# A change to a kernel

A Trainium2 kernel in raw Bass. Each change is traced through the code before it is run; then its result is given, and at the end why.

## The inputs

From the reference program:

~~~python
kernel_name = 'mk_flamingo_gated_d4_seqx_r8_c46f9c'
~~~

The reference program's inputs, by name, type and shape:

~~~text
x: float32 [8, 256, 128]
ctx_1024: float32 [8, 256, 128]
mask_BxS2_ik0: int32 [8, 256]
g_xattn: float32 [4]
g_ffn: float32 [4]
L0_xattn_Wq: float32 [128, 128]
L0_xattn_bq: float32 [128]
L0_xattn_Wk: float32 [128, 128]
L0_xattn_bk: float32 [128]
L0_xattn_Wv: float32 [128, 128]
L0_xattn_bv: float32 [128]
L0_xattn_Wo: float32 [128, 128]
L0_xattn_bo: float32 [128]
L0_ffn_base_w: float32 [128, 128]
L0_ffn_base_b: float32 [128]
L0_ffn_lora_A: float32 [8, 128, 16]
L0_ffn_lora_B: float32 [8, 16, 128]
L0_ffn_router_w: float32 [8, 128]
L0_ffn_router_b: float32 [8]
L1_xattn_Wq: float32 [128, 128]
L1_xattn_Wk: float32 [128, 128]
L1_xattn_Wv: float32 [128, 128]
L1_xattn_bv: float32 [128]
L1_xattn_Wo: float32 [128, 128]
L1_xattn_bo: float32 [128]
L1_ffn_router_w: float32 [64, 128]
L1_ffn_e_bias: float32 [64]
L1_ffn_Wg: float32 [64, 128, 64]
L1_ffn_Wu: float32 [64, 128, 64]
L1_ffn_Wd: float32 [64, 64, 128]
L1_ffn_SWg: float32 [128, 128]
L1_ffn_SWu: float32 [128, 128]
L1_ffn_SWd: float32 [128, 128]
L2_xattn_w_q: float32 [128, 128]
L2_xattn_w_k: float32 [128, 128]
L2_xattn_w_v: float32 [128, 128]
L2_xattn_w_o: float32 [128, 128]
L2_ffn_router_w: float32 [128, 14]
L2_ffn_w1: float32 [14, 128, 256]
L2_ffn_b1: float32 [14, 256]
L2_ffn_w2: float32 [14, 256, 128]
L2_ffn_b2: float32 [14, 128]
L3_xattn_Wq: float32 [128, 128]
L3_xattn_Wk: float32 [128, 128]
L3_xattn_Wv: float32 [128, 128]
L3_xattn_Wo: float32 [128, 128]
L3_xattn_bq: float32 [128]
L3_xattn_bk: float32 [128]
L3_xattn_bv: float32 [128]
L3_xattn_bo: float32 [128]
L3_ffn_q_w: float32 [128, 128]
L3_ffn_q_b: float32 [128]
L3_ffn_k_w: float32 [128, 64]
L3_ffn_k_b: float32 [64]
L3_ffn_v_w: float32 [128, 64]
L3_ffn_v_b: float32 [64]
L3_ffn_o_w: float32 [128, 128]
L3_ffn_o_b: float32 [128]
L3_ffn_router_w: float32 [128, 8]
L3_ffn_router_b: float32 [8]
L3_ffn_w1: float32 [8, 128, 256]
L3_ffn_b1: float32 [8, 256]
L3_ffn_w2: float32 [8, 256, 128]
L3_ffn_b2: float32 [8, 128]
~~~

## The kernel

This version passes the check below. Parts that the changes do not touch are left out, as marked.

~~~python
from contextlib import ExitStack
import concourse.bass as bass
from concourse import mybir
F32 = mybir.dt.float32
F16 = mybir.dt.float16
BF16 = mybir.dt.bfloat16
I32 = mybir.dt.int32
ACT = mybir.ActivationFunctionType
ALU = mybir.AluOpType
AX = mybir.AxisListType
P = 128
B, S, D = 8, 256, 128
T = B * S
NT = T // P
CH = 512
NC = T // CH
H, DH = 16, 8
EPS = 1e-5
BIG = float(2.0 ** 100)
HALF = 32768.0
NPAIR = B * H // 2
NUNIT = NPAIR // 4
LEAD = 11
WARM = (512, 256)
VW = DH + 1
ATT = [
# ... lines 27 to 32 left out
MOE = [
# ... lines 34 to 53 left out
W_N = n
# ... lines 55 to 66 left out
C_N = C_OFF["zero"] + 4
# ... lines 68 to 75 left out
R_N = n
SEL_OFF = {0: 0, 1: 128, 2: 128 + 32 * 128, 3: 128 + 32 * 128 + 14 * 128}
SEL_N = 128 * (1 + 32 + 14 + 8)
WF = 3 * 33 * 128
SPLIT = {0: (1, 7, 528, 0), 1: (1, 0, 495, 9 * 528), 2: (2, 5, 652, 0), 3: (3, 8, 256, 0), 4: (3, 0, 128, 8 * 256)}
def build(nc, dr, out):
    with ExitStack() as ctx:
        def sb(name, shape, dt=F32):
            return ctx.enter_context(nc.sbuf_tensor(name, shape, dt))
        def sem(name):
            return ctx.enter_context(nc.semaphore(name))
        ps = ctx.enter_context(nc.psum_tensor("ps", [P, 8, CH], F32))
# ... lines 88 to 107 left out
        V = sb("V", [P, NT, H, VW])
# ... lines 109 to 117 left out
        Ks = sb("Ks", [P, 4, 4, S], F16)
# ... lines 119 to 131 left out
        rt = work[:, 0:4096].rearrange("p (r t e) -> p r t e", r=4, t=NT)
        coef = work[:, 4224:5248].bitcast(F16).rearrange("p (t e) -> p t e", t=NT)
        hid = work[:, 0:2048].rearrange("p (r k c) -> p r k c", r=2, k=2)
        hparts = work[:, 2048:4096].bitcast(F16).rearrange("p (r k c) -> p r k c", r=4, k=2)
        yT = work[:, 4096:4608]
        scrQ = nc.dram_tensor("scrQ", [4, 32, 4, T], F16, kind="Internal").ap()
        scrK = nc.dram_tensor("scrK", [4, 32, 4, T], F16, kind="Internal").ap()
        scrC = nc.dram_tensor("scrC", [64, T], F32, kind="Internal").ap()
# ... lines 140 to 147 left out
        sem = StageSemaphores(nc)
# ... lines 149 to 161 left out
            def _(sp):
                sp.dma_start(out.rearrange("b (t p) d -> p (b t) d", p=P),
                             x[:].rearrange("p (t d) -> p t d", d=D)).then_inc(s_out, 16)
                sp.wait_ge(s_out, 16)
class StageSemaphores:
    COUNT = 44
    def __init__(self, nc):
        free = sorted(nc.free_semaphores)
        self.nc, self.turn, self.open, self.used = nc, 0, [], 0
        self.first = []
        for n in free:
            if all(n + i in free for i in range(2 * self.COUNT)):
                self.first = [n, n + self.COUNT]
                break
    def next_stage(self):
        for s in self.open:
            self.nc.release_semaphore(s)
        last = range(self.first[self.turn], self.first[self.turn] + self.COUNT)
        self.open, self.used, self.turn = [], 0, 1 - self.turn
        return last
    def __call__(self, name):
        assert self.used < self.COUNT
        s = self.nc.alloc_semaphore(name=name, num=self.first[self.turn] + self.used)
        self.used += 1
        self.open.append(s)
        return s
def bc(ap, shape):
    return ap.to_broadcast(shape)
def setup_stage(nc, st, dr, sem):
# ... lines 191 to 200 left out
    with nc.Block() as block:
        @block.sync
        def _(sp):
            sp.dma_start(ao[:].rearrange("p (t d) -> p t d", d=D),
                         dr["ctx"].rearrange("b (t p) d -> p (b t) d", p=P)).then_inc(s_ctx, 16)
            sp.dma_start(ident[:], dr["ident"]).then_inc(s_ctx, 16)
            with nc.allow_non_contiguous_dma(reason="one mask value a descriptor, 2048 of them once"):
                sp.dma_start(qmaski, dr["mask"].rearrange("b (t p) -> p (b t)", p=P)).then_inc(s_in, 16)
            sp.dma_start(x[:].rearrange("p (t d) -> p t d", d=D),
                         dr["x"].rearrange("b (t p) d -> p (b t) d", p=P)).then_inc(s_in, 16)
            sp.dma_start(wp[:], dr["wpack"]).then_inc(s_in, 16)
            sp.dma_start(cols[:], dr["cols"]).then_inc(s_in, 16)
            sp.dma_start(rows[:], dr["rows"].partition_broadcast(P)).then_inc(s_in, 16)
            sp.dma_start(b2[:], dr["b2"].rearrange("a e d -> e a d")).then_inc(s_in, 16)
            sp.dma_start(maski, dr["mask"].rearrange("b s -> (b s)").partition_broadcast(P)).then_inc(s_in, 16)
            sp.wait_ge(s_qrows, 1)
            sp.wait_ge(s_krows, 1)
            for i in range(4):
                sp.dma_start(st["scrQ"][i, 24:32].rearrange("r a t -> (r a) t"), st["coefT"][0:32]).then_inc(s_const, 16)
                sp.dma_start(st["scrK"][i, 25:32].rearrange("r a t -> (r a) t"), st["krows"]).then_inc(s_const, 16)
            sp.wait_ge(s_const, 128)
        @block.tensor
        def _(pe):
            pe.wait_ge(s_ctx, 32)
            for c in range(NC):
                for k in range(4):
                    t = 4 * c + k
                    ins = pe.transpose(ps[:, c, k * P:(k + 1) * P], ao[:, t * D:(t + 1) * D], ident[:])
                ins.then_inc(s_t, 1)
        @block.gpsimd
        def _(pool):
            pool.memset(st["krows"], -HALF).then_inc(s_krows, 1)
            pool.memset(st["mx"][:], 0.0)
            pool.memset(st["V"][:], 1.0)
            pool.wait_ge(s_mask, 256)
            pool.wait_ge(s_scaled, 1)
            pool.tensor_tensor(st["place"][:], st["placef"][:, 0], st["placef"][:, 1], ALU.add)
        @block.scalar
        def _(act):
            for i in range(4):
                r = slice(32 * i, 32 * i + 32)
                for odd in range(2):
                    act.dma_start(st["maskf"][r, odd], dr["causal"].rearrange(
                        "(c r two) m k -> two r c m k", c=2, two=2)[odd]).then_inc(s_mask, 16)
                    act.dma_start(st["placef"][r, odd], dr["ident"].rearrange(
                        "(c r two) k -> two r c k", c=2, two=2)[odd]).then_inc(s_mask, 16)
            for c in range(NC):
                act.wait_ge(s_t, c + 1)
                act.copy(ctxT[:, c * CH:(c + 1) * CH], ps[:, c, :])
            act.wait_ge(s_in, 112)
            act.activation(st["gate"][:], rows[:, R_OFF["g"]:R_OFF["g"] + 8], ACT.Tanh)
        @block.vector
        def _(dve):
            dve.memset(st["neghalf"][:], -0.5)
            dve.memset(st["coefT"][:], 0.0)
            dve.drain()
            dve.memset(st["coefT"][0:4, :], HALF).then_inc(s_qrows, 1)
            dve.wait_ge(s_ctx, 32)
            dve.tensor_copy(st["identh"][:], ident[:])
            dve.wait_ge(s_in, 112)
            dve.tensor_copy(st["b2h"][:, 0], b2[:])
            dve.drain()
            dve.tensor_tensor(st["b2h"][:, 1], b2[:], st["b2h"][:, 0], ALU.subtract)
            dve.tensor_scalar(st["keep"][:], maski, 0.0, None, ALU.not_equal)
            dve.tensor_scalar(st["qkeep"][:], qmaski, 0.0, None, ALU.not_equal)
            dve.wait_ge(s_mask, 256)
            even, odd = st["maskf"][:, 0], st["maskf"][:, 1]
            dve.tensor_scalar(odd, odd, float(2.0 ** -20), None, ALU.mult)
            dve.tensor_scalar(st["placef"][:, 0], st["placef"][:, 0], float(2.0 ** 40), None, ALU.mult)
            dve.tensor_scalar(st["placef"][:, 1], st["placef"][:, 1], float(2.0 ** -40), None,
                              ALU.mult).then_inc(s_scaled, 1)
            dve.drain()
            for kind in range(3):
                dve.scalar_tensor_tensor(st["maskq"][:, :, kind, :], even[:, :, 2 - kind, :], 1.0 / BIG,
                                         odd[:, :, 2 - kind, :], ALU.mult, ALU.add)
# ... lines 276 to 289 left out
def norm_vector(nc, st, dve, s_rstd, s_xn):
    dve.drain()
    dve.wait_ge(s_rstd, 1)
    for t in range(NT):
        tile = slice(t * D, (t + 1) * D)
        ins = dve.tensor_scalar(st["xn"][:, tile], st["x"][:, tile], st["mom"][:, 4, t:t + 1],
                                st["rstd"][:, t:t + 1], ALU.subtract, ALU.mult)
        if t % 4 == 3:
            ins.then_inc(s_xn, 1)
def norm_pool(nc, st, pool, s_var, s_rstd):
    pool.wait_ge(s_var, 1)
    pool.tensor_tensor(st["rstd"][:], st["mom"][:, 5, :], st["neghalf"][:], ALU.pow).then_inc(s_rstd, 1)
def norm_tensor(nc, st, pe, s_xn, s_xt, bank0):
    for c in range(NC):
        pe.wait_ge(s_xn, c + 1)
        for k in range(4):
            t = 4 * c + k
            ins = pe.transpose(st["ps"][:, bank0 + c, k * P:(k + 1) * P], st["xn"][:, t * D:(t + 1) * D],
                               st["ident"][:])
        ins.then_inc(s_xt, 1)
def norm_scalar(nc, st, act, s_xt, s_xc, bank0):
    for c in range(NC):
        act.wait_ge(s_xt, c + 1)
        act.copy(st["xnT"][:, c * CH:(c + 1) * CH], st["ps"][:, bank0 + c, :]).then_inc(s_xc, 1)
def norm_stage(nc, st, sem, tag):
    ended = sem.next_stage()
# ... lines 316 to 318 left out
        def _(dve):
            norm_statistics(nc, st, dve, s_var)
            norm_vector(nc, st, dve, s_rstd, s_xn)
        @block.gpsimd
        def _(pool):
            pool.sem_clear(ended)
            norm_pool(nc, st, pool, s_var, s_rstd)
        @block.tensor
        def _(pe):
            norm_tensor(nc, st, pe, s_xn, s_xt, 4)
        @block.scalar
        def _(act):
            norm_scalar(nc, st, act, s_xt, s_xc, 4)
def load_batch(st, queue, b, loaded):
    for dst, src in ((st["Qs"], st["scrQ"]), (st["Ks"], st["scrK"])):
        queue.dma_start(dst[:, b % 4], src[:, :, :, b * S:(b + 1) * S].rearrange("i r a t -> (i r) a t")).then_inc(
            loaded, 16)
def load_experts(nc, st, sp, l, dr):
    for i, k in enumerate(("wg", "wu", "wd") if l == 1 else ("w1", "w2")):
        n = MOE[l]["cols"]
        sp.dma_start(st["wf"][:, i * n:(i + 1) * n], dr[f"L{l}_{k}"]).then_inc(st["wsem"][l], 16)
def turn_step(u):
    return LEAD + 4 * u + 8
def out_step(c):
    return NPAIR + 4 * c if c < 3 else turn_step(NUNIT - 1) + 1
# ... lines 344 to 358 left out
ROWS_AT, TURN_AT, OUT_AT = ring_places()
STEPS = out_step(3) + 2
def attention_stage(nc, st, sem, a, dr):
# ... lines 362 to 367 left out
    Qs, Ks, prob, ao, outT, rsum, xnT = (st[k] for k in ("Qs", "Ks", "prob", "ao", "outT", "rsum", "xnT"))
# ... lines 369 to 373 left out
    NB = 3 if causal else 2
    BW = 128 if causal else 256
    W1 = NB * BW
    PIECES = 4 if causal else 2
    SKEW = PIECES // 2
    OB = 7
    IT = 2 * NC
# ... lines 381 to 391 left out
    scored = [sem(f"a{a}_scored{k}") for k in range(2)]
    exped, weighted, taken = sem(f"a{a}_exped"), sem(f"a{a}_weighted"), sem(f"a{a}_taken")
    turned = sem(f"a{a}_turned")
    o_turned, o_copied, o_projected = (sem(f"o{a}_{k}") for k in ("turned", "copied", "projected"))
    layer, first_unit, cut, origin = SPLIT[a]
    wsem = st["wsem"][layer]
    def w(k):
        o = W_OFF[k, a]
        return wp[:, o:o + D]
    def bias_of(i):
        o = C_OFF["kq"[i // NC], a]
        return cols[:, o:o + 1]
    def by_pool(i):
        return masked and i < NC
    def wait_low(eng, i):
        if by_pool(i):
            eng.wait_ge(low_masked, i + 1)
        else:
            eng.wait_ge(low, i + 1 - (NC if masked else 0))
    def blocks(bank):
        return ps[:, bank, 0:W1].rearrange("p (n w) -> p n w", n=NB)
    with nc.Block() as block:
        @block.tensor
        def _(pe):
            def project(i):
                c = i % NC
                if i >= NC and not own:
                    pe.wait_ge(s_xc, c + 1)
                elif i >= NC:
                    wait_low(pe, c)
                data = src if i < NC else xnT
                pe.matmul(ps[:, c, :], w("kq"[i // NC]), data[:, c * CH:(c + 1) * CH],
                          start=True, stop=True).then_inc(projected, 1)
            def project_values(c):
                for k in range(4):
                    t = 4 * c + k
                    ins = pe.matmul(ps[:, 4 + c, k * P:(k + 1) * P], src[:, t * P:(t + 1) * P], w("v"),
                                    start=True, stop=True)
                ins.then_inc(v_projected, 1)
# ... lines 431 to 454 left out
            def where(n, i):
                head = 2 * (n % 8) + i
                return n // 8 % 4, head // 4, slice(32 * (head % 4), 32 * (head % 4) + 32)
            def row_piece(n, i, j):
# ... lines 459 to 461 left out
                if j == 0:
                    ins = pe.matmul(M[:, 0:BW], q[:, 0:128], k[:, 0:BW], start=True, stop=False)
                elif j == 1:
                    ins = pe.matmul(M[:, BW:BW + 256], q[:, 128:256], k[:, 0:256], start=False, stop=not causal)
                else:
# ... lines 467 to 473 left out
            def score_piece(m, i, j):
# ... lines 475 to 477 left out
                if j == 0:
                    ins = pe.matmul(M[:, 0:256], k[:, 0:128], q[:, 0:256], start=True, stop=False)
                elif j == 1:
                    ins = pe.matmul(M[:, 256:W1], k[:, 128:256], q[:, 512 - W1:256], start=False, stop=not causal)
                else:
                    c = j - 2
                    to = blocks(bank)[:, 0:3:2, 64 * c:64 * c + 64]
                    at = place[r, c:c + 1, 64 * c:64 * c + 64]
                    if causal == "strict" and c == 0:
                        pe.matmul(to[:, 0], maskq[r, c, 0, :], at[:, 0], start=False, stop=False)
                        ins = pe.matmul(to[:, 1], maskq[r, c, 1, :], at[:, 0], start=False, stop=False)
# ... lines 489 to 493 left out
            def keep_warm(n):
                if n == 0:
                    pe.wait_ge(v_copied, NC)
                for width in WARM:
                    pe.matmul(ps[:, OB, 0:width], place[0:32, 0, :], keep[0:32, 0:width], start=True, stop=True)
            def values(k):
                b, at = k // 4, k % 4
                pe.wait_ge(exped, 4 * k + 4)
                if k > 0 and k % 2 == 0:
                    pe.wait_ge(taken, k // 2)
                for kt in range(2):
                    first = 128 * kt if causal else 0
                    for j in range(4):
                        ins = pe.matmul(ps[32 * j:32 * j + VW, OB, 256 * (k % 2) + first:256 * (k % 2) + 256],
                                        V[:, 2 * b + kt, 4 * at + j, :],
                                        prob[:, (4 * k + j) % 8, 256 * kt:256 * kt + 256 - first],
                                        start=(kt == 0), stop=(kt == 1))
                        if kt == 1:
                            ins.then_inc(weighted, 1)
            def turn_sums(u):
                item = TURN_AT[u]
                pe.wait_ge(taken, u + 1)
                pe.wait_ge(rows_read, item - 1)
                for c in range(4):
                    at = 256 * (c % 2) + 128 * (c // 2)
                    ins = pe.transpose(ps[:, 2 * (item % 2), 128 * c:128 * c + 128], outT[:, u % 2, at:at + 128], ident[:])
                ins.then_inc(turned, 1)
            def turn_output(c):
                item = OUT_AT[c]
                pe.wait_ge(rows_read, max(item - 1, TURN_AT[4 * c + 3] + 1))
                for k in range(4):
                    t = 4 * c + k
                    ins = pe.transpose(ps[:, 2 * (item % 2), k * P:(k + 1) * P], ao[:, t * D:(t + 1) * D], ident[:])
                ins.then_inc(o_turned, 1)
            def project_output(c):
                bank = 2 * (OUT_AT[c] % 2) + 1
                pe.wait_ge(o_copied, c + 1)
                if own:
                    ins = pe.matmul(ps[:, bank, :], w("o"), aoT, start=True, stop=True)
                else:
                    for k in range(4):
                        ins = pe.matmul(ps[:, bank, k * P:(k + 1) * P], aoT[:, k * P:(k + 1) * P], w("o"),
                                        start=True, stop=True)
                ins.then_inc(o_projected, 1)
            for n in range(STEPS):
# ... lines 539 to 553 left out
                for j in range(PIECES + SKEW):
                    if j == SKEW and 1 <= m < NPAIR:
                        pe.wait_ge(exped, 2 * m - 1)
                    for i in range(2):
                        if 0 <= m < NPAIR and 0 <= j - SKEW * i < PIECES:
                            score_piece(m, i, j - SKEW * i)
                    for i in range(2):
                        if n < NPAIR and j < PIECES:
                            row_piece(n, i, j)
                if n < LEAD:
                    keep_warm(n)
                if m >= 3 and m % 2 == 1 and (m - 3) // 2 < NPAIR // 2:
                    values((m - 3) // 2)
                for u in range(NUNIT):
# ... lines 568 to 575 left out
        def _(act):
            def take_high(i):
                if i >= 4:
                    act.wait_ge(written[i % 4], 48)
                if by_pool(i):
                    act.wait_ge(kept, i + 1)
                    act.copy(parts[:, i % 4, 0, :], kf[:, i, :]).then_inc(high, 1)
                else:
                    act.wait_ge(projected, i + 1)
                    act.activation(parts[:, i % 4, 0, :], ps[:, i % NC, :], ACT.Identity, bias=bias_of(i),
                                   scale=1.0).then_inc(high, 1)
            def copy_normed(c):
                if own:
                    return
                act.wait_ge(s_xt, c + 1)
                act.copy(xnT[:, c * CH:(c + 1) * CH], ps[:, c, :]).then_inc(s_xc, 1)
            def take(u):
                act.wait_ge(weighted, 8 * u + 8)
                if u >= 2:
                    act.wait_ge(turned, u - 1)
                act.copy(outT[:, u % 2, :], ps[:, OB, :]).then_inc(taken, 1)
            for i in range(NC):
                take_high(i)
            copy_normed(0)
            copy_normed(1)
            take_high(NC)
            copy_normed(2)
            take_high(NC + 1)
            copy_normed(3)
            take_high(NC + 2)
            take_high(NC + 3)
            for k in range(4):
                act.wait_ge(written[k], 96)
            for m in range(NPAIR):
                if m == 0 and first_unit > 0:
                    load_experts(nc, st, act, layer, dr)
                for i in range(2):
                    g = 2 * m + i
                    act.wait_ge(scored[i], m + 1)
                    if g >= 8 and g % 4 == 0:
                        act.wait_ge(weighted, g - 4)
                    act.activation(prob[:, g % 8, 0:W1], ps[:, 4 + g % 3, 0:W1], ACT.Exp,
                                   scale=float(att["dk"]) ** -0.5).then_inc(exped, 1)
                if m >= 5 and m % 4 == 1:
                    take((m - 5) // 4)
            take(NUNIT - 1)
        @block.vector
        def _(dve):
            def keep_keys(i):
                dve.wait_ge(projected, i + 1)
                dve.scalar_tensor_tensor(kf[:, i, :], ps[:, i, :], bias_of(i), keep[:, i * CH:(i + 1) * CH],
                                         ALU.add, ALU.mult).then_inc(kept, 1)
            def take_low(i):
                dve.wait_ge(high, i + 1)
                dve.scalar_tensor_tensor(parts[:, i % 4, 1, :], ps[:, i % NC, :], bias_of(i), parts[:, i % 4, 0, :],
                                         ALU.add, ALU.subtract).then_inc(low, 1)
            def add_value_bias(c):
                dve.wait_ge(v_projected, c + 1)
                dve.tensor_tensor(
                    V[:, 4 * c:4 * c + 4, :, 0:DH],
                    ps[:, 4 + c, :].rearrange("p (t h d) -> p t h d", t=4, h=H),
                    bc(rows[:, R_OFF["v", a]:R_OFF["v", a] + D].rearrange("p (o h d) -> p o h d", o=1, h=H),
                       [P, 4, H, DH]), ALU.add).then_inc(v_copied, 1)
# ... lines 639 to 654 left out
            def turn_maxima(u):
                dve.wait_ge(max_ready, u + 1)
                if u >= 2:
                    dve.wait_ge(max_in[u % 2], 64 * (u // 2))
                dve.transpose(mxT[:, u % 2].rearrange("p n r -> p (n r)"),
                              mx[:, u % 2].rearrange("p n r -> p (n r)")).then_inc(max_turned, 1)
# ... lines 661 to 671 left out
            def copy_turned(c):
                dve.wait_ge(o_turned, c + 1)
                dve.tensor_copy(aoT, ps[:, 2 * (OUT_AT[c] % 2), :]).then_inc(o_copied, 1)
# ... lines 675 to 696 left out
            for n in range(STEPS):
                if n < NPAIR:
                    b0 = 2 * (ROWS_AT[n] % 2)
                    dve.wait_ge(rows_done, 2 * n + 2)
                    dve.tensor_reduce(bmax[:, n // 4 % 2, 2 * (n % 4):2 * (n % 4) + 2, 0:NB],
                                      ps[:, b0:b0 + 2, 0:W1].rearrange("p i (n w) -> p i n w", n=NB), AX.X,
                                      ALU.max).then_inc(rows_read, 1)
                if causal and n < NPAIR and n % 4 == 3:
                    bm = bmax[:, n // 4 % 2]
                    dve.drain()
                    dve.tensor_tensor(bm[:, :, 1], bm[:, :, 1], bm[:, :, 2], ALU.max).then_inc(heads_read, 1)
                if n >= 5 and n % 4 == 1 and (n - 5) // 4 < NUNIT:
                    turn_maxima((n - 5) // 4)
                for u in range(NUNIT):
# ... lines 711 to 718 left out
        def _(pool):
            pool.sem_clear(ended)
            if not own:
                norm_pool(nc, st, pool, s_var, s_rstd)
            if masked:
                for i in range(NC):
                    pool.wait_ge(high, i + 1)
                    pool.tensor_tensor(parts[:, i, 1, :], kf[:, i, :], parts[:, i, 0, :],
                                       ALU.subtract).then_inc(low_masked, 1)
            wparts = wf[:].bitcast(F16).rearrange("p (c two) -> p two c", two=2)
            for u in range(NUNIT):
                if causal:
                    pool.wait_ge(heads_read, u + 1)
                else:
                    pool.wait_ge(rows_read, ROWS_AT[4 * u + 3] + 1)
                if u >= 2:
                    pool.wait_ge(max_turned, u - 1)
                bm = bmax[:, u % 2]
                to = mx[:, u % 2].rearrange("p (a q) r -> p a q r", q=2)[:, :, :, 0:4]
                pool.tensor_scalar(to.rearrange("p a q i -> p a i q"),
                                   bm[:, :, 0:2].rearrange("p (a i) q -> p a i q", a=2), 1.0 / HALF, None,
                                   ALU.mult).then_inc(max_ready, 1)
                if u < first_unit:
                    continue
                if u == first_unit:
                    pool.wait_ge(wsem, 16 * MOE[layer]["mats"])
                at = slice(origin + cut * (u - first_unit),
                           min(origin + cut * (u - first_unit + 1), MOE[layer]["mats"] * MOE[layer]["cols"]))
                part = whi[:, 0:at.stop - at.start]
                pool.tensor_copy(part, wf[:, at])
                pool.drain()
                pool.tensor_tensor(wparts[:, 1, at], wf[:, at], part, ALU.subtract)
                pool.drain()
                pool.tensor_copy(wparts[:, 0, at], part)
                pool.drain()
        @block.sync
        def _(sp):
            def write(i):
                scr, groups = ((st["scrK"], (0, 2, 1)), (st["scrQ"], (0, 1, 2)))[i // NC]
                tokens = slice(i % NC * CH, (i % NC + 1) * CH)
                for n, g in enumerate(groups):
                    if n == 0:
                        sp.wait_ge(high, i + 1)
                    elif n == 2:
                        wait_low(sp, i)
                    sp.dma_start(scr[:, 8 * g:8 * g + 8, :, tokens].rearrange("i d a t -> (d a) i t"),
                                 parts[:, i % 4, n // 2, :]).then_inc(written[i % 4], 16)
            def load(b):
                sp.wait_ge(written[b // 2], 96)
                load_batch(st, sp, b, loaded[b % 4])
            if a == 0:
                sp.dma_start(st["sel"][:], dr["sel"]).then_inc(st["wsem"][0], 16)
            sp.wait_ge(bias_made, 1)
            sp.dma_start(st["scrK"][:, 24], biasrow).then_inc(bias_written, 16)
            for i in range(NC + 2):
                write(i)
            sp.wait_ge(bias_written, 16)
            load(0)
            write(NC + 2)
            load(1)
            write(NC + 3)
            load(2)
            load(3)
            def maxima(u):
                sp.wait_ge(max_turned, u + 1)
                b, half = u // 2, u % 2
                rows_of = Qs[25:128:32, b % 4, 2 * half:2 * half + 2, :].rearrange("i a (c b r) -> i b (a c) r", c=2, b=4)
                for k in range(4):
                    sp.dma_start(rows_of[:, k], mxT[32 * k:32 * k + 4, u % 2]).then_inc(max_in[u % 2], 16)
            for n in range(NPAIR + 2):
                if n >= 6 and n % 4 == 2:
                    maxima((n - 6) // 4)
                if n >= 19 and n % 8 == 3 and (n - 19) // 8 + 4 < B:
                    b = (n - 19) // 8 + 4
                    for i in range(2):
                        sp.wait_ge(scored[i], 8 * (b - 3))
                    load(b)
            maxima(NUNIT - 1)
            for k in range(2):
                sp.wait_ge(max_in[k], 64 * (NUNIT // 2))
def route_stage(nc, st, sem, l, dr):
    ended = sem.next_stage()
    ps, xnT, wp, rows, rt, top, small, coef = (
        st[k] for k in ("ps", "xnT", "wp", "rows", "rt", "top", "small", "coef"))
    E = MOE[l]["E"]
    own = l == 3
# ... lines 805 to 813 left out
    def wide(v, e=E):
        return bc(v.rearrange("p (t o) -> p t o", o=1), [P, NT, e])
    with nc.Block() as block:
        @block.sync
        def _(sp):
            if l >= 1:
                for c in range(NC):
                    sp.wait_ge(s_copied, c + 1)
                    sp.dma_start(st["scrC"][0:E, c * CH:(c + 1) * CH], crows[0:E, c, :]).then_inc(st["s_coef"], 16)
        @block.tensor
        def _(pe):
            if not own:
                norm_tensor(nc, st, pe, s_xn, s_xt, 4)
            for t in range(NT):
                if not own and t % 4 == 0:
                    pe.wait_ge(s_xc, t // 4 + 1)
                ins = pe.matmul(lg[:, t, :], xnT[:, t * P:(t + 1) * P], wp[:, W_OFF["r", l]:W_OFF["r", l] + E],
                                start=True, stop=True)
            ins.then_inc(s_l, 1)
            pe.wait_ge(s_c, 1)
            if l >= 1:
                for t in range(NT):
                    ins = pe.transpose(ps[0:E, 4 + t // 4, t % 4 * P:(t % 4 + 1) * P], Bf[:, t, :], st["ident"][:])
                    if t % 4 == 3:
                        ins.then_inc(s_rows, 1)
            if l == 1:
                return
            turned = ps[:, 2:4, :].rearrange("p b c -> p (b c)").bitcast(F16)
            for t in range(NT):
                ins = pe.transpose(turned[0:2 * E, t * P:(t + 1) * P], coef[:, t, 0:2 * E], st["identh"][:])
            ins.then_inc(s_t, 1)
        @block.gpsimd
        def _(pool):
            pool.sem_clear(ended)
            if not own:
                norm_pool(nc, st, pool, s_var, s_rstd)
            if l > 0:
                for c in range(NC):
                    pool.wait_ge(s_xh, c + 1)
                    sl = slice(c * CH, (c + 1) * CH)
                    pool.tensor_tensor(xh[:, 1, sl], xnT[:, sl], xh[:, 0, sl], ALU.subtract)
        @block.scalar
        def _(act):
            if not own:
                norm_scalar(nc, st, act, s_xt, s_xc, 4)
            if l > 0:
                for c in range(NC):
                    if not own:
                        act.wait_ge(s_xc, c + 1)
                    act.copy(xh[:, 0, c * CH:(c + 1) * CH], xnT[:, c * CH:(c + 1) * CH]).then_inc(s_xh, 1)
            if l == 1:
                act.wait_ge(s_l, 1)
                act.activation(A, lg, ACT.Sigmoid).then_inc(s_a, 1)
            else:
                act.wait_ge(s_d, 1)
                act.activation(Bf, Bf, ACT.Exp).then_inc(s_a, 1)
            if l >= 1:
                for c in range(NC):
                    act.wait_ge(s_rows, c + 1)
                    act.copy(crows[0:E, c, :], ps[0:E, 4 + c, :]).then_inc(s_copied, 1)
            if l == 1:
                return
            act.wait_ge(s_t, 1)
            turned = ps[:, 2:4, :].rearrange("p b c -> p (b c)").bitcast(F16)
            act.copy(st["coefT"][0:2 * E, :], turned[0:2 * E, :])
        @block.vector
        def _(dve):
            if not own:
                norm_statistics(nc, st, dve, s_var)
                norm_vector(nc, st, dve, s_rstd, s_xn)
            dve.wait_ge(s_l, 1)
            if l == 1:
                G = 8
                eb = bc(rows[:, R_OFF["ebias"]:R_OFF["ebias"] + E].rearrange("p (o e) -> p o e", o=1), [P, NT, E])
                dve.wait_ge(s_a, 1)
                dve.tensor_tensor(Bf, A, eb, ALU.add)
                dve.drain()
                g4 = [v.rearrange("p t (g e) -> p (t g) e", g=G) for v in (A, Bf, Cf, Df)]
                m1, m2, cnt, gs = (small[:, i, :, :] for i in range(4))
                m1f, m2f, cntf = (v.rearrange("p t (g o) -> p (t g) o", o=1) for v in (m1, m2, cnt))
                dve.tensor_reduce(m1f, g4[1], AX.X, ALU.max)
                dve.drain()
                dve.tensor_tensor(g4[2], g4[1], bc(m1f, [P, NT * G, 8]), ALU.is_equal)
                dve.drain()
                dve.tensor_reduce(cntf, g4[2], AX.X, ALU.add)
                dve.scalar_tensor_tensor(Df.rearrange("p t e -> p (t e)"), Cf.rearrange("p t e -> p (t e)"), -BIG,
                                         Bf.rearrange("p t e -> p (t e)"), ALU.mult, ALU.add)
                dve.drain()
                dve.tensor_reduce(m2f, g4[3], AX.X, ALU.max)
                dve.tensor_scalar(cnt, cnt, 1.5, None, ALU.is_ge)
                dve.drain()
                dve.tensor_tensor(gs, cnt, m1, ALU.mult)
                dve.tensor_scalar(cnt, cnt, 1.0, BIG, ALU.subtract, ALU.mult)
                dve.drain()
                dve.tensor_tensor(gs, gs, cnt, ALU.add)
                dve.drain()
                dve.tensor_tensor(gs, gs, m2, ALU.max)
                dve.drain()
                dve.tensor_tensor(gs, gs, m1, ALU.add)
                dve.drain()
                for t in range(NT):
                    dve.max(top[:, t, :], gs[:, t, :])
                dve.drain()
                dve.tensor_tensor(gs, gs, wide(top[:, :, 3], G), ALU.is_ge)
                dve.drain()
                dve.tensor_tensor(g4[2], g4[1], bc(gs.rearrange("p t (g o) -> p (t g) o", o=1), [P, NT * G, 8]),
                                  ALU.mult)
                dve.drain()
                for t in range(NT):
                    dve.max(top[:, t, :], Cf[:, t, :])
                dve.drain()
                for t in range(NT):
                    dve.match_replace(Df[:, t, :], top[:, t, :], Cf[:, t, :], -BIG)
                dve.drain()
                dve.tensor_scalar(Df, Df, -BIG / 2, None, ALU.is_le)
                dve.drain()
                dve.tensor_tensor(Bf, A, Df, ALU.mult)
                scale, tiny = 2.5, 1e-20
            else:
                if l == 2:
                    dve.tensor_copy(A, lg)
                else:
                    rb = rows[:, R_OFF["r", l]:R_OFF["r", l] + E].rearrange("p (o e) -> p o e", o=1)
                    dve.tensor_tensor(A, lg, bc(rb, [P, NT, E]), ALU.add)
                dve.drain()
                for t in range(NT):
                    dve.max(top[:, t, :], A[:, t, :])
                dve.drain()
                dve.tensor_tensor(Bf, A, wide(top[:, :, 0]), ALU.subtract).then_inc(s_d, 1)
                dve.tensor_tensor(Cf, A, wide(top[:, :, 0 if l == 2 else 1]), ALU.is_ge)
                dve.drain()
                dve.wait_ge(s_a, 1)
                scale, tiny = {0: (2.0, None), 2: (1.0, None), 3: (0.3, 1e-8)}[l]
                s0 = small[:, 0, :, 0]
                if l != 0:
                    dve.tensor_reduce(s0, Bf, AX.X, ALU.add)
                    dve.drain()
                    dve.reciprocal(s0, s0)
                    dve.drain()
                    dve.tensor_tensor(Bf, Bf, wide(s0), ALU.mult)
                    dve.drain()
                dve.tensor_tensor(Bf, Bf, Cf, ALU.mult)
            dve.drain()
            if l != 2:
                s1 = small[:, 1, :, 0]
                dve.tensor_reduce(s1, Bf, AX.X, ALU.add)
                dve.drain()
                if tiny:
                    dve.tensor_scalar(s1, s1, tiny, None, ALU.add)
                    dve.drain()
                dve.reciprocal(s1, s1)
                dve.drain()
                dve.tensor_scalar(s1, s1, scale, None, ALU.mult)
                dve.drain()
                dve.tensor_tensor(Bf, Bf, wide(s1), ALU.mult)
                dve.drain()
            if l == 1:
                dve.sem_inc(s_c, 1)
                return
            dve.tensor_copy(coef[:, :, 0:E], Bf)
            dve.drain()
            dve.tensor_tensor(coef[:, :, E:2 * E], Bf, coef[:, :, 0:E], ALU.subtract).then_inc(s_c, 1)
def adapter_stage(nc, st, sem):
    ended = sem.next_stage()
    ps, x, xnT, wp, hid, sel, coefT = (st[k] for k in ("ps", "x", "xnT", "wp", "hid", "sel", "coefT"))
    E = MOE[0]["E"]
    up, acted, weighed, down = (sem(f"e0_{k}") for k in ("up", "copied", "weighed", "down"))
    GB, CB, YB = 0, 2, 4
    g = st["gate"][:, 4:5]
    base, down_w, up_w = (wp[:, W_OFF[k]:W_OFF[k] + D] for k in ("base", "loraB", "loraA"))
    with nc.Block() as block:
        @block.gpsimd
        def _(pool):
            pool.sem_clear(ended)
        @block.tensor
        def _(pe):
            def do_up(c):
                chunk = slice(c * CH, (c + 1) * CH)
                if c == 0:
                    pe.wait_ge(st["wsem"][0], 16)
                if c >= 2:
                    pe.wait_ge(weighed, c - 1)
                pe.matmul(ps[:, GB + c % 2, :], up_w, xnT[:, chunk], start=True, stop=True)
                pe.matmul(ps[:, CB + c % 2, :], sel[0:2 * E, SEL_OFF[0]:SEL_OFF[0] + P], coefT[0:2 * E, chunk],
                          start=True, stop=True).then_inc(up, 1)
            do_up(0)
            for c in range(NC):
                if c + 1 < NC:
                    do_up(c + 1)
                for k in range(4):
                    tok = slice(c * CH + k * P, c * CH + (k + 1) * P)
                    y = ps[:, YB + c, k * P:(k + 1) * P]
                    pe.matmul(y, xnT[:, tok], base, start=True, stop=False)
                    if k == 0:
                        pe.wait_ge(weighed, c + 1)
                    ins = pe.matmul(y, hid[:, c % 2, 1, k * P:(k + 1) * P], down_w, start=False, stop=True)
                ins.then_inc(down, 1)
        @block.scalar
        def _(act):
            for c in range(NC):
                if c >= 2:
                    act.wait_ge(weighed, c - 1)
                act.wait_ge(up, c + 1)
                act.copy(hid[:, c % 2, 0, :], ps[:, GB + c % 2, :]).then_inc(acted, 1)
        @block.vector
        def _(dve):
            x3 = x[:].rearrange("p (t d) -> p t d", d=D)
            bias = st["rows"][:, R_OFF["base"]:R_OFF["base"] + D].rearrange("p (o d) -> p o d", o=1)
            dve.scalar_tensor_tensor(x3, bc(bias, [P, NT, D]), g, x3, ALU.mult, ALU.add)
            for c in range(NC):
                dve.wait_ge(acted, c + 1)
                if c >= 2:
                    dve.wait_ge(down, c - 1)
                dve.tensor_tensor(hid[:, c % 2, 1, :], hid[:, c % 2, 0, :], ps[:, CB + c % 2, :],
                                  ALU.mult).then_inc(weighed, 1)
            for c in range(NC):
                dve.wait_ge(down, c + 1)
                xc = x[:, c * CH:(c + 1) * CH]
                dve.scalar_tensor_tensor(xc, ps[:, YB + c, :], g, xc, ALU.mult, ALU.add)
def expert_stage(nc, st, sem, l):
    ended = sem.next_stage()
    ps, x, xn, xh, wf, cols, hid, hparts, yT, sel, coefT, b2h = (
        st[k] for k in ("ps", "x", "xn", "xh", "wf", "cols", "hid", "hparts", "yT", "sel", "coefT", "b2h"))
    m_ = MOE[l]
    E, f, N, per = m_["E"], m_["f"], m_["blocks"], 1 if l == 1 else 2
    gated = l == 1
    LAG = 3
    lead = LAG + 1 + (N - LAG - 1) % (4 if l == 1 else 8)
    up, acted, weighed, first, second, down = (
        sem(f"e{l}_{k}") for k in ("up", "activated", "weighed", "first_part", "second_part", "down"))
    copied, turned, added = (sem(f"e{l}_{k}") for k in ("y_copied", "y_turned", "y_added"))
    GB, UB, CB, YB = 0, 2, 4, 6
    cwide, scrC = st["cwide"], st["scrC"]
    ring = st["weighted_ring"]
    coefs_in = [sem(f"e{l}_coefs_in{k}") for k in range(4)]
    TURNS = 4 if gated else 8
    g = st["gate"][:, 4 + l:5 + l]
    wparts = wf[:].bitcast(F16).rearrange("p (c two) -> p two c", two=2)
    PRODUCTS = ((0, 0), (0, 1), (1, 0))
    def act_out(b):
        return hid[:, b % 2, 0, :] if gated else ps[:, GB + b % 2, :]
    def gated_out(b):
        return ps[:, CB + b % 2, :]
    def weighted(b):
        return ring[:, b % 4, :]
    def weight_parts(which, part, j):
        return wparts[:, part, bass.ds(j * P + which * N * P, P)]
    def steps(c, eng, body):
        for s in range(lead):
            body(s, s)
        with eng.Fori(0, (N - lead) // TURNS) as it:
            for k in range(TURNS):
                body(it * TURNS + (lead + k), lead + k)
    with nc.Block() as block:
        @block.sync
        def _(sp):
            sp.wait_ge(st["s_coef"], 16 * NC * l)
            if not gated:
                for q in range(NC * E):
                    if q >= 4:
                        sp.wait_ge(weighed, 2 * q - 4)
                    sp.dma_start(cwide[:, q % 4, :], scrC[q % E, q // E * CH:(q // E + 1) * CH].partition_broadcast(
                        P)).then_inc(coefs_in[q % 4], 16)
                return
            for c in range(NC):
                for j in range(N - 1):
                    if 32 * c + j >= 4:
                        sp.wait_ge(weighed, 2 + N * c + j - 2 if j >= 4 else 2 + N * c - 3 + j)
                    for half in range(2):
                        sp.dma_start(cwide[64 * half:64 * half + 64, j % 4, :],
                                     scrC[2 * j + half, c * CH:(c + 1) * CH].partition_broadcast(64)).then_inc(
                                         coefs_in[j % 4], 16)
        @block.gpsimd
        def _(pool):
            pool.sem_clear(ended)
            pool.sem_inc(second, 2)
            def split(c, s, r):
                m = N * c
                pool.wait_ge(first, s + (m + 1))
                pool.tensor_tensor(hparts[:, (m + r) % 4, 1, :], weighted(m + r),
                                   hparts[:, (m + r) % 4, 0, :], ALU.subtract).then_inc(second, 1)
            for c in range(NC):
                steps(c, pool, lambda s, r: split(c, s, r))
        @block.tensor
        def _(pe):
            pe.sem_inc(down, 4)
            def product(out, which, j, c):
                for i, (wpart, xpart) in enumerate(PRODUCTS):
                    ins = pe.matmul(out, weight_parts(which, wpart, j), xh[:, xpart, c * CH:(c + 1) * CH],
                                    start=(i == 0), stop=(i == 2))
                return ins
            def do_up(c, s, r):
                m = N * c
                pe.wait_ge(weighed, s + (m + 1))
                if gated:
                    product(ps[:, UB + (m + r) % 2, :], 1, s, c)
                ins = product(ps[:, GB + (m + r) % 2, :], 0, s, c)
                ins.then_inc(up, 1)
            def do_down(c, s, r, opens, closes):
                m = N * c
                pe.wait_ge(second, s + (m + 3))
                for i, (wpart, hpart) in enumerate(PRODUCTS):
                    ins = pe.matmul(ps[:, YB + c % 2, :], weight_parts(m_["mats"] - 1, wpart, s),
                                    hparts[:, (m + r) % 4, hpart, :], start=(opens and i == 0),
                                    stop=(closes and i == 2))
                ins.then_inc(down, 1)
            def turn(c):
                pe.wait_ge(copied, c + 1)
                for k in range(4):
                    ins = pe.transpose(ps[:, YB + c % 2, k * P:(k + 1) * P], yT[:, k * P:(k + 1) * P],
                                       st["ident"][:])
                ins.then_inc(turned, 1)
            for c in range(NC):
                def step(s, r):
                    do_up(c, s, r)
                    if r < LAG:
                        if c > 0:
                            do_down(c - 1, N - LAG + r, N - LAG + r, False, r == LAG - 1)
                        return
                    if r == LAG:
                        if c >= 2:
                            pe.wait_ge(added, c - 1)
                        if l > 1:
                            for part in range(2):
                                pe.matmul(ps[:, YB + c % 2, :], b2h[0:2 * E, part, l - 2, :],
                                          coefT[0:2 * E, c * CH:(c + 1) * CH], start=(part == 0), stop=False)
                    do_down(c, s - LAG, r - LAG, r == LAG and l == 1, False)
                steps(c, pe, step)
                if c > 0:
                    turn(c - 1)
            for r in range(N - LAG, N):
                do_down(NC - 1, r, r, False, r == N - 1)
            turn(NC - 1)
        @block.scalar
        def _(act):
            def activate(c, s, r):
                m = N * c
                act.wait_ge(weighed, s + (m + 1))
                act.wait_ge(up, s + (m + 1))
                bias = 0.0 if l < 2 else cols[:, bass.ds(s + C_OFF["b1", l], 1)]
                act.activation(act_out(m + r), ps[:, GB + (m + r) % 2, :], f,
                               bias=bias).then_inc(acted, 1)
            def first_part(c, s, r):
                m = N * c
                act.wait_ge(down, s + m)
                act.wait_ge(weighed, s + (m + 2))
                act.copy(hparts[:, (m + r - 1) % 4, 0, :], weighted(m + r - 1)).then_inc(first, 1)
            def copy_output(c):
                if c > 0:
                    act.wait_ge(turned, c)
                act.wait_ge(down, N * (c + 1) + 4)
                act.copy(yT, ps[:, YB + c % 2, :]).then_inc(copied, 1)
            for c in range(NC):
                def step(s, r):
                    activate(c, s, r)
                    if c > 0 or r > 0:
                        first_part(c, s, r)
                    if c > 0 and r == LAG:
                        copy_output(c - 1)
                steps(c, act, step)
            first_part(NC, 0, 0)
            copy_output(NC - 1)
        @block.vector
        def _(dve):
            dve.sem_inc(weighed, 2)
            if l == 3:
                dve.scalar_tensor_tensor(x[:], xn[:], g, x[:], ALU.mult, ALU.add)
            def weigh(c, s, r):
                m = N * c
                h0, h1 = act_out(m + r), weighted(m + r)
                q = E * c + r // 2
                coef = cwide[:, (r - 1) % 4 if gated else q % 4, :]
                dve.wait_ge(acted, s + (m + 1))
                if m + r >= 4:
                    dve.wait_ge(second, s + (m - 1))
                if not gated and r % 2 == 0:
                    dve.wait_ge(coefs_in[q % 4], s * 2 + (16 * (q // 4 + 1) - 2 * r))
                if gated and isinstance(s, int) and s == 0:
                    dve.tensor_tensor(h1, h0, ps[:, UB + (m + r) % 2, :], ALU.mult).then_inc(weighed, 1)
                    return
                if gated:
                    dve.wait_ge(coefs_in[(r - 1) % 4], s * 8 + (32 * (8 * c + (r - 1) // 4 + 1) - 8 * r))
                    dve.tensor_tensor(gated_out(m + r), h0, ps[:, UB + (m + r) % 2, :], ALU.mult)
                    dve.drain()
                    h0 = gated_out(m + r)
                dve.tensor_tensor(h1, h0, coef, ALU.mult).then_inc(weighed, 1)
            def add(c):
                dve.wait_ge(turned, c + 1)
                xc = x[:, c * CH:(c + 1) * CH]
                dve.scalar_tensor_tensor(xc, ps[:, YB + c % 2, :], g, xc, ALU.mult, ALU.add).then_inc(added, 1)
            for c in range(NC):
                steps(c, dve, lambda s, r: weigh(c, s, r))
                if c > 0:
                    add(c - 1)
            add(NC - 1)
_OUT = (B, S, D)
def kernel(**inputs):
    import numpy as np
    import concourse.bacc as bacc
    from concourse.bass_utils import run_bass_kernel_spmd
    a = {k: np.asarray(v) for k, v in inputs.items()}
    def dims_major(w):
        return w.reshape(w.shape[0], H, DH).transpose(0, 2, 1).reshape(w.shape[0], H * DH)
    def pad_heads(w):
        return np.concatenate([w.reshape(w.shape[0], H, 4), np.zeros((w.shape[0], H, 4), np.float32)],
                              axis=2).reshape(w.shape[0], H * DH)
    xa = [{k: a[f"L{l}_xattn_{n}"].T for k, n in zip("qkvo", ("Wq", "Wk", "Wv", "Wo"))} for l in (0, 1, 3)]
    xa.insert(2, {k: a[f"L2_xattn_w_{k}"].T for k in "qkvo"})
    xa.append({"q": a["L3_ffn_q_w"], "k": pad_heads(a["L3_ffn_k_w"]), "v": pad_heads(a["L3_ffn_v_w"]),
               "o": pad_heads(a["L3_ffn_o_w"][0:64].T).T})
    zero = np.zeros((1, D), np.float32)
    bias = [{k: a[f"L0_xattn_b{k}"][None] for k in "qkvo"},
            {"q": zero, "k": zero, "v": a["L1_xattn_bv"][None], "o": a["L1_xattn_bo"][None]},
            {k: zero for k in "qkvo"},
            {k: a[f"L3_xattn_b{k}"][None] for k in "qkvo"},
            {"q": a["L3_ffn_q_b"][None], "k": pad_heads(a["L3_ffn_k_b"][None]),
             "v": pad_heads(a["L3_ffn_v_b"][None]), "o": a["L3_ffn_o_b"][None]}]
    w = []
    for m in xa:
        w += [dims_major(m["q"]), dims_major(m["k"]), m["v"], m["o"]]
    w += [a["L0_ffn_base_w"].T, a["L0_ffn_lora_A"].transpose(1, 0, 2).reshape(D, P),
          a["L0_ffn_lora_B"].reshape(P, D)]
    w += [a["L0_ffn_router_w"].T, a["L1_ffn_router_w"].T, a["L2_ffn_router_w"], a["L3_ffn_router_w"]]
    cols = []
    for m in bias:
        cols += [dims_major(m["q"]), dims_major(m["k"])]
    cols += [a["L0_ffn_base_b"][None], a["L2_ffn_b1"].reshape(28, P), a["L3_ffn_b1"].reshape(16, P), zero]
    def constant_rows(parts):
        out = np.zeros((1, D), np.float32)
        for i, p in enumerate(parts):
            out[0, 16 * i:16 * i + 16] = p
        return out
    cols += [constant_rows([BIG]), constant_rows([998244352.0, 1753088.0, 2560.0]), a["L3_ffn_o_b"][None]]
    rows = []
    for m in bias:
        rows += [m["v"], m["o"]]
    rows += [a["L0_ffn_base_b"][None], a["L0_ffn_router_b"][None], a["L3_ffn_router_b"][None], a["L1_ffn_e_bias"][None],
             a["g_xattn"][None], a["g_ffn"][None]]
    sel = np.zeros((P, SEL_N), np.float16)
    for l in range(4):
        E = MOE[l]["E"]
        n = {0: 1, 1: 32, 2: 14, 3: 8}[l]
        for i in range(n):
            for j in range(P):
                e = {0: j // 16, 1: 2 * i + j // 64}.get(l, i)
                sel[[e, e + E], SEL_OFF[l] + i * P + j] = 1
    low = np.tril(np.ones((P, P), np.float32))
    strict = np.tril(np.ones((P, P), np.float32), -1)
    strict0 = strict.copy()
    strict0[0, 0] = 1
    causal = np.stack([np.where(m > 0, 0.0, -BIG).astype(np.float32) for m in (low, strict, strict0)], axis=1)
    def pairs_of(g, s):
        return np.concatenate([s, g.transpose(1, 0, 2).reshape(D, 64 * 64)], axis=1)
    def down(w2):
        return w2.transpose(1, 0, 2).reshape(P, -1)
    b2 = np.zeros((2, 28, D), np.float32)
    b2[0, 0:14] = b2[0, 14:28] = a["L2_ffn_b2"]
    b2[1, 0:8] = b2[1, 8:16] = a["L3_ffn_b2"]
    arrays = {
        "x": a["x"], "ctx": a["ctx_1024"], "mask": a["mask_BxS2_ik0"],
        "wpack": np.concatenate(w, axis=1), "cols": np.concatenate(cols, axis=0).T, "rows": np.concatenate(rows, axis=1)[0],
        "b2": b2, "ident": np.eye(P, dtype=np.float32), "causal": causal, "sel": sel,
        "L1_wg": pairs_of(a["L1_ffn_Wg"], a["L1_ffn_SWg"]), "L1_wu": pairs_of(a["L1_ffn_Wu"], a["L1_ffn_SWu"]),
        "L1_wd": np.concatenate([a["L1_ffn_SWd"], down(a["L1_ffn_Wd"].reshape(32, P, D))], axis=1),
        "L2_w1": a["L2_ffn_w1"].transpose(1, 0, 2).reshape(D, 14 * 256),
        "L2_w2": down(a["L2_ffn_w2"].reshape(28, P, D)),
        "L3_w1": a["L3_ffn_w1"].transpose(1, 0, 2).reshape(D, 8 * 256),
        "L3_w2": down(a["L3_ffn_w2"].reshape(16, P, D)),
    }
    arrays = {k: np.ascontiguousarray(v) for k, v in arrays.items()}
    nc = bacc.Bacc("TRN2", target_bir_lowering=False, num_devices=1)
    dr = {k: nc.dram_tensor(f"in_{k}", v.shape, mybir.dt.from_np(v.dtype), kind="ExternalInput").ap()
          for k, v in arrays.items()}
    out = nc.dram_tensor("out", _OUT, F32, kind="ExternalOutput").ap()
    build(nc, dr, out)
    r = run_bass_kernel_spmd(nc, [{f"in_{k}": v for k, v in arrays.items()}], core_ids=[0])
    return r.results[0]["out"]
~~~

## The check

Each version is built for the chip and then run in the instruction-level simulator with its race detector on. The run must end, and the outputs must be finite and agree with the reference within bounds. A version can fail by a data race, a semaphore race, a deadlock, NaN or inf, wrong values, a read of memory that it has not written, or a refusal by the build. The simulator fills memory that was never written with NaN and refuses most reads of bytes that still belong to an earlier tile.

## Change 1, to the kernel above

~~~diff
--- before.py
+++ after.py
@@ -1089,7 +1089,12 @@
             pool.sem_inc(second, 2)
             def split(c, s, r):
                 m = N * c
-                pool.wait_ge(first, s + (m + 1))
+                if gated:
+                    pool.wait_ge(first, s + (m + 1))
+                elif r % 2 == 0:
+                    pool.wait_ge(first, s + (m + 2))
+                else:
+                    pool.wait_ge(weighed, s + (m + 3))
                 pool.tensor_tensor(hparts[:, (m + r) % 4, 1, :], weighted(m + r),
                                    hparts[:, (m + r) % 4, 0, :], ALU.subtract).then_inc(second, 1)
             for c in range(NC):
@@ -1157,7 +1162,8 @@
                 m = N * c
                 act.wait_ge(down, s + m)
                 act.wait_ge(weighed, s + (m + 2))
-                act.copy(hparts[:, (m + r - 1) % 4, 0, :], weighted(m + r - 1)).then_inc(first, 1)
+                act.copy(hparts[:, (m + r - 1) % 4, 0, :], weighted(m + r - 1)).then_inc(
+                    first, 1 if gated else 2)
             def copy_output(c):
                 if c > 0:
                     act.wait_ge(turned, c)
@@ -1166,12 +1172,13 @@
             for c in range(NC):
                 def step(s, r):
                     activate(c, s, r)
-                    if c > 0 or r > 0:
+                    if (c > 0 or r > 0) and (gated or r % 2 == 1):
                         first_part(c, s, r)
                     if c > 0 and r == LAG:
                         copy_output(c - 1)
                 steps(c, act, step)
-            first_part(NC, 0, 0)
+            if gated:
+                first_part(NC, 0, 0)
             copy_output(NC - 1)
         @block.vector
         def _(dve):
@@ -1196,7 +1203,12 @@
                     dve.tensor_tensor(gated_out(m + r), h0, ps[:, UB + (m + r) % 2, :], ALU.mult)
                     dve.drain()
                     h0 = gated_out(m + r)
-                dve.tensor_tensor(h1, h0, coef, ALU.mult).then_inc(weighed, 1)
+                if gated or r % 2 == 0:
+                    dve.tensor_tensor(h1, h0, coef, ALU.mult).then_inc(weighed, 1)
+                    return
+                dve.wait_ge(down, s + (m + 1))
+                dve.tensor_tensor(h1, h0, coef, ALU.mult)
+                dve.tensor_tensor(hparts[:, (m + r) % 4, 0, :], h0, coef, ALU.mult).then_inc(weighed, 1)
             def add(c):
                 dve.wait_ge(turned, c + 1)
                 xc = x[:, c * CH:(c + 1) * CH]
~~~

### Trace

1. Hunks in order.
 - `split` (gpsimd): the gated stage keeps `first >= s+m+1`. Ungated even `r` waits `first >= s+m+2`; ungated odd `r` waits `weighed >= s+m+3`. It touches `hparts` parts 0 and 1 and the `weighted` ring.
 - `first_part` (scalar): the increment of `first` becomes 2 when ungated.
 - scalar `step`: `first_part` runs only at odd `r` when ungated. The tail `first_part(NC, 0, 0)` runs only when gated.
 - `weigh` (vector): ungated odd `r` waits `down >= s+m+1`, writes `weighted`, then writes `hparts[:, (m+r)%4, 0, :]` from PSUM times `coef`, and increments `weighed` on the second instruction.

2. Does the gated stage l=1 change? Each new branch tests `gated` first: `split` keeps its wait, the increment is 1, `first_part` runs under the old condition, the tail call remains, and `weigh` takes the first arm. The `return` comes after the last statement. Nothing changes there.

3. Parity under the loops. For l=2, the later sums need N=28 (`b1` has 28 columns): lead = 4 + 24%8 = 4, with 3 trips of 8. For l=3, N=16: lead = 4 + 12%8 = 8, with 1 trip of 8. `r` is static and `s = it*8 + r`, so `r % 2` matches `s`. `m = N*c` is even, so global block b = m+s has the parity of `r`, and `(m+r)%4` equals b%4.

4. Counts. `weighed` starts at 2, so block b leaves it at b+3. `down` starts at 4, so block b leaves it at b+5. `second` starts at 2, so block b leaves it at b+3. Ungated `first` is raised for even blocks only: block 0 gives 2, block 2 gives 4, block b gives b+2.

5. Does `split` wait for its own block?
 - b=0: `first >= 2`, met by the copy of block 0 at scalar step 1.
 - b=1: `weighed >= 4`, which block 1 leaves.
 - b=14: `first >= 16`, met by block 14's copy.
 - Last, N=28: b=110 waits `first >= 112`, met by the copy at scalar step 111; b=111 waits `weighed >= 114`, exactly the final value.
 
 No wait passes one block early.

6. Who writes part 0 of every block? Scalar step b (odd) copies block b-1 (even), through `(m + r - 1) % 4` and `weighted(m + r - 1)`. Vector writes odd blocks. At c>0, r=0 the old copy was of block N*c-1, which is odd and now vector's. The removed tail call was for block 4N-1, also odd. Each slot gets one writer per block, with none missing.

7. Could the odd write by vector overwrite a slot still being read? The slot of b was last used by b-4. The readers were matmuls of `do_down(b-4)`, which leaves `down` = b+1, exactly the new wait. For b=5 the wait is 6, not covered by the initial 4, so block 1's down must finish. For b=1 and 3 the waits are 2 and 4, and those slots have no earlier reader in the stage. Pool's read by `split(b-4)` is covered by `second >= b-1`. No overwrite there.

8. Pool writes part 1 and formerly inherited its protection from scalar's `down` wait through `first`. For an odd b it now inherits vector's `down >= b+1` through `weighed`. For even b, scalar's `first_part` at step b+1 waits `down >= b+1`, again the end of block b-4. The removed odd `first_part` calls lose nothing that another wait does not carry.

9. Ring reuse. Vector writes `ring[b%4]` after `second >= b-1`, meaning `split(b-4)` finished. If b-4 is even, that split waited on `first`, so the scalar copy of it had also finished reading. If odd, pool was the only reader. Both are ordered.

10. The first odd multiply carries no increment, and pool reads its ring result. Is it finished when `weighed` rises? The Trainium skill's TensorE page calls the VectorE queue strict FIFO, but that alone does not state completion. In this code `placef[:, 0]` is written without an increment, the following vector instruction raises `s_scaled`, and pool reads `placef[:, 0]` on it. The two new multiplies likewise stream in order, and the later one covers a full 512 columns after the first. There is no read-after-write between the pair: both read `h0` and `coef`, and the outputs are distinct. This is the thinnest order in the change, supported by that identical construction.

11. PSUM. `h0 = ps[:, b%2, :]` is now read twice. The next writer is `do_up(b+2)`, which waits `weighed >= b+3`, raised only by the second read. Scalar activation of b+2 waits for the same value. Meanwhile up and activation of b+1 use the other bank, and downs use banks 6 and 7. No collision.

12. `coef` is also read twice. The sync queue refills slot q%4 after `weighed >= 2q-4`; the last user of q-4 is block 2q-7, which leaves 2q-4, raised after both reads. For q=4 the wait is 4, left by block 1. Closed by the moved increment.

13. Can vector's wait on `down` form a cycle? At block b, `acted` already requires `up(b)`. The tensor queue runs `do_down(b-4)` in step b-1, before `do_up(b)`. That down needs `split(b-4)`: odd, it needs only `weighed` of b-4, already done; no later vector work is involved. Even splits need scalar's copy at step b'+1: scalar first activates b'+1, which needs `up(b'+1)`, and that follows only `do_down(b'-3)`. It then needs `weighed` of b'. All point to earlier work.

14. Chunk boundary, N=28, c=1. Step r=1 is b=29: vector waits `down >= 30`, block 25, issued at tensor step 28 before up(29). At r=3 (odd) scalar does activate, first part of block 30, then `copy_output(0)` waiting `down >= 32`, block 27, issued at r=2. At c=2, r=3 tensor waits `added >= 1`, made before vector starts chunk 2. At the end, downs 109 to 111 need splits 109 to 111, all fed, and the final `copy_output` waits `down >= 116`, block 111's value.

15. Operands. The new multiply reads one PSUM fp32 tensor and one SBUF fp32 tensor and writes contiguous fp16 in SBUF, [128, 512]; vector already writes fp16 `parts` this way. The VectorE compute is fp32 internally, so the high part is the rounded product. Pool then subtracts that actual stored value, so high plus low still restores the product.

16. Semaphore hygiene. `first` has scalar as sole raiser and `weighed` has vector alone; pool is only a new waiter. An increment of 2 on a compute instruction is new: the Trainium skill's overview lists compute semaphores as incremented by 1. The printed code already uses `pool.sem_inc(second, 2)` and `then_inc(..., 16)` on DMAs, but no compute `then_inc` above 1. No printed line refuses it, yet it remains a residual build risk.

17. Weighing: slot reuse, counts, final trips and order all hold. The riskiest new access is vector's direct write of `hparts` part 0, closed by `dve.wait_ge(down, s + (m + 1))`. The leftovers are the increment of 2 and the uncounted first multiply. The forecast is a pass.

Verdict before the run: it passes the check (chance of passing: 88 in 100).

### Result

The version passed the check. It also gave the right result on a Trainium2 chip.

## Why change 1 passed

A near version failed with a data race:

~~~text
RaceCondition: Single-core race (core 0)
READ(Ks) without proper synchronization with prior op WRITE(Ks) which is DVE instruction #1098, but this READ is only synchronized with DVE instructions through #1097.
Prior Instruction I-13733 : DVE TensorTensor wait:S[e2_down]>=2 out=[dt.float32@Ks_set+512:[[2048, 128], [1, 512]]] in=[dt.float32@ps_set+512:[[4096, 128], [1, 512]], dt.float32@Qs_set:[[2048, 128], [1, 512]]] op=AluOpType.mult 
[cut]
~~~

From that version to this one:

~~~diff
--- before.py
+++ after.py
@@ -1040,6 +1040,6 @@
     LAG = 3
     lead = LAG + 1 + (N - LAG - 1) % (4 if l == 1 else 8)
-    up, acted, weighed, first, first_odd, second, down = (
-        sem(f"e{l}_{k}") for k in ("up", "activated", "weighed", "first_part", "first_part_odd", "second_part", "down"))
+    up, acted, weighed, first, second, down = (
+        sem(f"e{l}_{k}") for k in ("up", "activated", "weighed", "first_part", "second_part", "down"))
     copied, turned, added = (sem(f"e{l}_{k}") for k in ("y_copied", "y_turned", "y_added"))
     GB, UB, CB, YB = 0, 2, 4, 6
@@ -1095,5 +1095,5 @@
                     pool.wait_ge(first, s + (m + 2))
                 else:
-                    pool.wait_ge(first_odd, s + (m + 1))
+                    pool.wait_ge(weighed, s + (m + 3))
                 pool.tensor_tensor(hparts[:, (m + r) % 4, 1, :], weighted(m + r),
                                    hparts[:, (m + r) % 4, 0, :], ALU.subtract).then_inc(second, 1)
@@ -1210,5 +1210,4 @@
                 dve.tensor_tensor(h1, h0, coef, ALU.mult)
                 dve.tensor_tensor(hparts[:, (m + r) % 4, 0, :], h0, coef, ALU.mult).then_inc(weighed, 1)
-                dve.sem_inc(first_odd, 2)
             def add(c):
                 dve.wait_ge(turned, c + 1)
~~~

The delicate spot is the odd-block ring write. `dve.tensor_tensor(h1, h0, coef, ALU.mult)` carries no increment, and Pool then reads it as `weighted(m + r)`. The order rests on two lines: the following multiply into `hparts[:, (m + r) % 4, 0, :]` with `.then_inc(weighed, 1)`, and Pool's `pool.wait_ge(weighed, s + (m + 3))`.

The near version kept that increment but made Pool wait on `first_odd`, raised by a separate `dve.sem_inc(first_odd, 2)`. Its message names I-13733, the DVE multiply with `wait:S[e2_down]>=2`, writing `Ks_set+512`. That wait is `s + (m + 1)` for block 1, so this is the first odd multiply, and the tensor is ring slot 1. The reader is likely Pool's subtraction, since the rest is cut. It was synchronized only through #1097, so the standalone increment did not cover #1098.

The deciding rule is in the Trainium skill's PSUM page: an increment attached to an engine instruction fires on its completion, while a sequencer increment does not wait for prior work to complete. That completion of the second multiply also covers the first is what the checker accepts. The page on VectorE states no such rule in words, though the code uses the same form for `placef` and `s_scaled`. `down` protects slot reuse; no run here removes that wait.

The trace in hindsight. The forecast was right. Step 10 decided it: it asked whether the uncounted first multiply is done when `weighed` rises, and closed this by the `placef` precedent. Step 17 named the direct `hparts` write as riskiest; the near version's message names the ring write.

Step 13 says an odd split "needs only `weighed` of b-4". Pool's queue is in order, so the even split of b-5 and scalar's copy for it must come first. That copy follows `up(b-4)`, so no cycle appears.

Step 3's block counts and step 15's fp16 `parts` rest on left-out lines. The result settles step 16: the build and checker accept an increment of 2 on a compute instruction.

To carry over. When a wait moves to another semaphore, check that its increment is attached to the producing engine instruction or a later one on that queue that the checker counts, or comes behind a wait on such an increment (as scalar's `first` comes behind its wait on `weighed`), not to a separate `sem_inc` with neither such a wait nor a drain before it.
